# A change to a kernel

A Trainium2 kernel in raw Bass. Each change is traced through the code before it is run; then its result is given, and at the end why.

## The inputs

The reference program's inputs, by name, type and shape:

~~~text
x: float32 [128, 128, 128]
adj: float32 [128, 128, 128]
L0_gnn_W: float32 [128, 128]
L0_gnn_b: float32 [128]
L0_gnn_alpha: float32 [1]
L0_ffn_gamma: float32 [128]
L0_ffn_beta: float32 [128]
L0_ffn_Wr: float32 [128, 8]
L0_ffn_br: float32 [8]
L0_ffn_W1: float32 [8, 128, 256]
L0_ffn_b1: float32 [8, 256]
L0_ffn_W2: float32 [8, 256, 128]
L0_ffn_b2: float32 [8, 128]
~~~

## The kernel

This version passes the check below.

~~~python
import math
from contextlib import ExitStack
import concourse.bass as bass
from concourse import mybir
F32 = mybir.dt.float32
F32R = mybir.dt.float32r
U32 = mybir.dt.uint32
ALU = mybir.AluOpType
ACT = mybir.ActivationFunctionType
AX = mybir.AxisListType
P = 128
T = 4
N = T * P
EPS = 1e-5
MIN_ALPHA = 1e-10
def after(group, n):
    half, parity = group
    return half + (parity + n) // 2, (parity + n) % 2
def number(group):
    return 2 * group[0] + group[1]
def build(nc, x, adj, W, b, alpha, gamma, beta, Wr, br, W1, b1, W2, b2, out):
    G = x.shape[0] // T
    E = W1.shape[0]
    C = W1.shape[2] // P
    K = E * C
    ROWS = K + E + 2
    HB = 2 * C
    FULL = (2, 4, 6)
    SPLIT = [e for e in range(E) if e not in FULL]
    S = len(SPLIT)
    PAIR = 2
    def exists(group):
        half, parity = group
        return not isinstance(half, int) or 0 <= 2 * half + parity < G
    def count(per_group, group, k):
        return per_group * number(group) + k
    def split_count(group, e):
        return count(S, group, SPLIT.index(e) + 1)
    x_v = x.rearrange("(g t) n f -> g n t f", t=T)
    adj_v = adj.rearrange("(g t) n m -> g n t m", t=T)
    out_v = out.rearrange("(g t) n f -> g n t f", t=T)
    ctx = ExitStack()
    with ctx:
        def sb(name, shape, dt=F32):
            return ctx.enter_context(nc.sbuf_tensor(name, shape, dt))
        def ps(name, shape):
            return ctx.enter_context(nc.psum_tensor(name, shape, F32))
        def sem(name):
            return ctx.enter_context(nc.semaphore(name))
        gates_dram = nc.dram_tensor("gates_scratch", (2, E, T, P), F32, kind="Internal").ap()
        ident = sb("ident", [P, P])
        minus_half = sb("minus_half", [P, 2 * T])
        euler = sb("euler", [P, T])
        iota_e = sb("iota_e", [P, E])
        small_rows = sb("small_rows", [P, P])
        small_cols = sb("small_cols", [P, P])
        b1_col = small_cols[:, 0:K]
        b2_col = small_cols[:, K:K + E]
        gamma_col = small_cols[:, K + E:K + E + 1]
        beta_col = small_cols[:, K + E + 1:K + E + 2]
        W_sb = sb("W_sb", [P, P])
        WT = sb("WT", [P, P])
        bias_bc = sb("bias_bc", [P, P])
        br_bc = sb("br_bc", [P, E])
        alpha_bc = sb("alpha_bc", [P, 1])
        alpha_eff = sb("alpha_eff", [P, 1])
        Wr_sb = sb("Wr_sb", [P, E])
        W2_sb = sb("W2_sb", [P, K * P])
        W1_hi = sb("W1_hi", [P, K * P], F32R)
        W1_lo = sb("W1_lo", [P, K * P], F32R)
        W2_hi = sb("W2_hi", [P, K * P], F32R)
        W2_lo = sb("W2_lo", [P, K * P], F32R)
        xt = sb("xt", [P, 2, T, P])
        at = sb("at", [P, 2, T, P])
        x_stats = sb("x_stats", [P, T, 6])
        x_mv = sb("x_mv", [P, T, 2])
        neg_mean = sb("neg_mean", [P, T])
        deg = sb("deg", [P, T])
        pow_in = sb("pow_in", [P, 2 * T])
        pow_out = sb("pow_out", [P, 2, 2 * T])
        r_d = sb("r_d", [P, T])
        neg_mean_r_d = sb("neg_mean_r_d", [P, T])
        alpha_deg = sb("alpha_deg", [P, T])
        xs = sb("xs", [P, T, P])
        a2 = sb("a2", [P, T, P])
        a2T = sb("a2T", [P, N])
        hT = sb("hT", [P, N])
        xb = sb("xb", [P, T, P])
        x1 = sb("x1", [P, 2, T, P])
        x1_stats = sb("x1_stats", [P, T, 6])
        x1_mv = sb("x1_mv", [P, T, 2])
        var2 = sb("var2", [P, T])
        neg_mean2 = sb("neg_mean2", [P, T])
        s2 = sb("s2", [P, T])
        neg_mean_s2 = sb("neg_mean_s2", [P, T])
        xc = sb("xc", [P, T, P])
        xn = sb("xn", [P, N])
        x_hi = sb("x_hi", [P, 2, N], F32R)
        x_lo = sb("x_lo", [P, 2, N], F32R)
        logits = sb("logits", [P, T, E])
        top_v = sb("top_v", [P, T, 8])
        top_i = sb("top_i", [P, T, 8], U32)
        gap = sb("gap", [P, T])
        z = sb("z", [P, T])
        z1 = sb("z1", [P, T])
        g12 = sb("g12", [P, T, 2])
        hot = sb("hot", [P, T, 2, E])
        hot_g = sb("hot_g", [P, T, 2, E])
        gates = sb("gates", [P, P])
        gatesT = sb("gatesT", [P, P])
        gate_bc = sb("gate_bc", [P, 2, E, N])
        W1_sb = gate_bc[:, 1].rearrange("p e n -> p (e n)")[:, 0:K * P]
        h32 = sb("h32", [P, 4, C, N])
        h_hi = sb("h_hi", [P, 4, C, N], F32R)
        h_lo = sb("h_lo", [P, 4, C, N], F32R)
        gated = sb("gated", [P, 2, N])
        acc = sb("acc", [P, 2, N])
        out_sb = sb("out_sb", [P, 2, T, P])
        ps_h = [ps(f"ps_h{k}", [P, N]) for k in range(HB)]
        ps_y = [ps(f"ps_y{k}", [P, N]) for k in range(2)]
        ps_a = ps("ps_a", [P, N])
        ps_b = ps("ps_b", [P, N])
        small_loaded, alpha_loaded = sem("small_loaded"), sem("alpha_loaded")
        w1_loaded, w2_loaded = sem("w1_loaded"), sem("w2_loaded")
        x_loaded = [sem(f"x_loaded{k}") for k in range(2)]
        adj_loaded = [sem(f"adj_loaded{k}") for k in range(2)]
        zeroed, ident_ready, consts_ready = sem("zeroed"), sem("ident_ready"), sem("consts_ready")
        setup_ps, setup_sb = sem("setup_ps"), sem("setup_sb")
        w_hi_done, w_split = sem("w_hi_done"), sem("w_split")
        alpha_ready = sem("alpha_ready")
        x_stats_ready, x_mv_ready = sem("x_stats_ready"), sem("x_mv_ready")
        deg_ready, pow_in_ready, pow_out_ready = sem("deg_ready"), sem("pow_in_ready"), sem("pow_out_ready")
        r_d_ready, scales_ready = sem("r_d_ready"), sem("scales_ready")
        xs_ready, a2_ready, xb_ready = sem("xs_ready"), sem("a2_ready"), sem("xb_ready")
        a2T_ps, a2T_ready = sem("a2T_ps"), sem("a2T_ready")
        hT_ps, hT_ready = sem("hT_ps"), sem("hT_ready")
        conv_ps, x1_ready = sem("conv_ps"), sem("x1_ready")
        x1_stats_ready, x1_mv_ready = sem("x1_stats_ready"), sem("x1_mv_ready")
        s2_scale_ready = sem("s2_scale_ready")
        var2_ready, s2_ready, xc_ready = sem("var2_ready"), sem("s2_ready"), sem("xc_ready")
        xcT_ps, xn_ready, x_hi_ready, x_lo_ready = sem("xcT_ps"), sem("xn_ready"), sem("x_hi_ready"), sem("x_lo_ready")
        logits_ps, logits_ready = sem("logits_ps"), sem("logits_ready")
        top_v_ready, top_ready = sem("top_v_ready"), sem("top_ready")
        z_ready, z1_ready, g1_ready, g2_ready = sem("z_ready"), sem("z1_ready"), sem("g1_ready"), sem("g2_ready")
        hot_ready, hot_g_ready, gates_ready = sem("hot_ready"), sem("hot_g_ready"), sem("gates_ready")
        gatesT_ps, gatesT_ready = sem("gatesT_ps"), sem("gatesT_ready")
        gates_stored = sem("gates_stored")
        gate_loaded = [sem(f"gate_loaded{k}") for k in range(E // PAIR)]
        hidden_ps, gelu_done = sem("hidden_ps"), sem("gelu_done")
        h_hi_ready, h_lo_ready = sem("h_hi_ready"), sem("h_lo_ready")
        y_ps, gated_ready, acc_ready = sem("y_ps"), sem("gated_ready"), sem("acc_ready")
        yT_ps, out_ready = sem("yT_ps"), sem("out_ready")
        stored = [sem(f"stored{k}") for k in range(2)]
        SMALL_LOADS = 8 * 16
        block = ctx.enter_context(nc.Block())
        def run(eng, start, body):
            start()
            body((0, 0))
            body((0, 1))
            with eng.Fori(1, G // 2 - 1) as half:
                body((half, 0))
                body((half, 1))
            body((G // 2 - 1, 0))
            body((G // 2 - 1, 1))
        @block.sync
        def _(sp):
            def load(g):
                p = g[1]
                if exists(after(g, -2)):
                    sp.wait_ge(xs_ready, count(1, after(g, -2), 1))
                    sp.wait_ge(a2_ready, count(1, after(g, -2), 1))
                    sp.wait_ge(xb_ready, count(1, after(g, -2), 1))
                sp.dma_start(xt[:, p], x_v[number(g)]).then_inc(x_loaded[p], 16)
                sp.dma_start(at[:, p], adj_v[number(g)]).then_inc(adj_loaded[p], 16)
            def spread_gates(g):
                p = g[1]
                sp.wait_ge(gatesT_ready, count(1, g, 1))
                if exists(after(g, -1)):
                    for k in range(E // PAIR):
                        sp.wait_ge(gate_loaded[k], count(16, after(g, -1), 16))
                sp.dma_start(gates_dram[p].rearrange("e t n -> t e n"), gatesT[0:T * E, :]).then_inc(gates_stored, 16)
                sp.wait_ge(gates_stored, count(16, g, 16))
                if exists(after(g, -2)):
                    sp.wait_ge(gated_ready, count(E, after(g, -2), E))
                for k in range(E // PAIR):
                    src = gates_dram[p, PAIR * k:PAIR * (k + 1)].rearrange("e t n -> (e t n)").partition_broadcast(P)
                    sp.dma_start(gate_bc[:, p, PAIR * k:PAIR * (k + 1), :].rearrange("p e n -> p (e n)"), src) \
                        .then_inc(gate_loaded[k], 16)
            def store(g):
                sp.wait_ge(out_ready, count(1, g, 1))
                sp.dma_start(out_v[number(g)], out_sb[:, g[1]]).then_inc(stored[g[1]], 16)
            def start():
                load((0, 0))
                load((0, 1))
                sp.wait_ge(small_loaded, SMALL_LOADS)
                sp.dma_start(W1_sb.rearrange("p (e h) -> p e h", e=E), W1.rearrange("e d h -> d e h")).then_inc(w1_loaded, 16)
                sp.dma_start(W2_sb[:, :].rearrange("p (k o) -> p k o", o=P),
                             W2.rearrange("e (c p) o -> p (e c) o", p=P)).then_inc(w2_loaded, 16)
                spread_gates((0, 0))
            def body(g):
                if exists(after(g, 2)):
                    load(after(g, 2))
                if exists(after(g, -1)):
                    store(after(g, -1))
                if exists(after(g, 1)):
                    spread_gates(after(g, 1))
            run(sp, start, body)
            store((G // 2 - 1, 1))
            for p in range(2):
                sp.wait_ge(stored[p], 16 * (G // 2))
        @block.gpsimd
        def _(pool):
            def degree_pow(g):
                pool.wait_ge(pow_in_ready, count(1, g, 1))
                if exists(after(g, -2)):
                    pool.wait_ge(x1_ready, count(1, after(g, -2), 1))
                nc.gpsimd.tensor_tensor(pow_out[:, g[1], :], pow_in[:, :], minus_half[:, :], ALU.pow) \
                    .then_inc(pow_out_ready, 1)
                if exists(after(g, -1)):
                    pool.wait_ge(xs_ready, count(1, after(g, -1), 1))
                    pool.wait_ge(a2_ready, count(1, after(g, -1), 1))
                pool.wait_ge(pow_out_ready, count(1, g, 1))
                nc.gpsimd.tensor_tensor(r_d[:, :], pow_out[:, g[1], 0:T], pow_out[:, g[1], T:2 * T], ALU.mult) \
                    .then_inc(r_d_ready, 1)
                nc.gpsimd.tensor_scalar(alpha_deg[:, :], pow_in[:, T:2 * T], alpha_eff[:, 0:1], None, ALU.mult)
                pool.wait_ge(r_d_ready, count(1, g, 1))
                nc.gpsimd.tensor_tensor(neg_mean_r_d[:, :], r_d[:, :], neg_mean[:, :], ALU.mult) \
                    .then_inc(scales_ready, 1)
            def add_bias(g):
                pool.wait_ge(x_loaded[g[1]], 16 * g[0] + 16)
                if exists(after(g, -1)):
                    pool.wait_ge(x1_ready, count(1, after(g, -1), 1))
                nc.gpsimd.tensor_tensor(xb[:, :, :], xt[:, g[1]], bias_bc[:, None, :].broadcast_to([P, T, P]), ALU.add) \
                    .then_inc(xb_ready, 1)
            def norm_pow(g):
                if exists(after(g, -1)):
                    pool.wait_ge(xc_ready, count(1, after(g, -1), 1))
                pool.wait_ge(var2_ready, count(1, g, 1))
                nc.gpsimd.tensor_tensor(s2[:, :], var2[:, :], minus_half[:, 0:T], ALU.pow).then_inc(s2_ready, 1)
                pool.wait_ge(s2_ready, count(1, g, 1))
                nc.gpsimd.tensor_tensor(neg_mean_s2[:, :], s2[:, :], neg_mean2[:, :], ALU.mult) \
                    .then_inc(s2_scale_ready, 1)
            def gate(g):
                pool.wait_ge(top_ready, count(1, g, 1))
                nc.gpsimd.tensor_tensor(z[:, :], euler[:, :], gap[:, :], ALU.pow).then_inc(z_ready, 1)
                pool.wait_ge(consts_ready, 1)
                pool.wait_ge(z_ready, count(1, g, 1))
                nc.gpsimd.tensor_scalar(z1[:, :], z[:, :], 1.0, None, ALU.add).then_inc(z1_ready, 1)
                pool.wait_ge(g1_ready, count(1, g, 1))
                nc.gpsimd.tensor_tensor(g12[:, :, 1], g12[:, :, 0], z[:, :], ALU.mult).then_inc(g2_ready, 1)
                pool.wait_ge(hot_ready, count(1, g, 1))
                pool.wait_ge(g2_ready, count(1, g, 1))
                nc.gpsimd.tensor_tensor(hot_g[:, :, :, :], hot[:, :, :, :],
                                        g12[:, :, :, None].broadcast_to([P, T, 2, E]), ALU.mult).then_inc(hot_g_ready, 1)
                if exists(after(g, -1)):
                    pool.wait_ge(gatesT_ps, count(1, after(g, -1), 1))
                pool.wait_ge(hot_g_ready, count(1, g, 1))
                nc.gpsimd.tensor_tensor(gates[:, 0:T * E].rearrange("p (t e) -> p t e", e=E), hot_g[:, :, 0, :],
                                        hot_g[:, :, 1, :], ALU.add).then_inc(gates_ready, 1)
            def start():
                nc.gpsimd.memset(ident[:, :], 0.0).then_inc(ident_ready, 1)
                nc.gpsimd.memset(small_rows[:, :], 0.0).then_inc(zeroed, 1)
                nc.gpsimd.memset(gates[:, :], 0.0)
                nc.gpsimd.memset(minus_half[:, :], -0.5)
                nc.gpsimd.memset(euler[:, :], math.e)
                nc.gpsimd.iota(iota_e[:, :], [[1, E]], base=0, channel_multiplier=0,
                               allow_small_or_imprecise_dtypes=True).then_inc(consts_ready, 1)
                pool.wait_ge(ident_ready, 1)
                nc.gpsimd.affine_select(out=ident[:, :], in_=ident[:, :], compare_op=ALU.not_equal, fill=1.0,
                                        base=0, pattern=[[-1, P]], channel_multiplier=1).then_inc(ident_ready, 1)
                pool.wait_ge(alpha_loaded, 16)
                nc.gpsimd.tensor_scalar(alpha_eff[:, :], alpha_bc[:, :], MIN_ALPHA, None, ALU.max).then_inc(alpha_ready, 1)
                pool.wait_ge(alpha_ready, 1)
                pool.wait_ge(consts_ready, 1)
                degree_pow((0, 0))
                pool.wait_ge(small_loaded, SMALL_LOADS)
                add_bias((0, 0))
                degree_pow((0, 1))
                norm_pow((0, 0))
                gate((0, 0))
                add_bias((0, 1))
            def body(g):
                if exists(after(g, 1)):
                    norm_pow(after(g, 1))
                if exists(after(g, 2)):
                    degree_pow(after(g, 2))
                if exists(after(g, 1)):
                    gate(after(g, 1))
                if exists(after(g, 2)):
                    add_bias(after(g, 2))
            run(pool, start, body)
        @block.scalar
        def _(act):
            def hidden(g, e):
                if e >= 4 or exists(after(g, -1)):
                    act.wait_ge(y_ps, count(E, g, e - 3))
                for c in range(C):
                    k = C * e + c
                    act.wait_ge(hidden_ps, count(K, g, k + 1))
                    nc.scalar.activation(h32[:, e % 4, c, :], ps_h[k % HB][:, :], ACT.Gelu, bias=b1_col[:, k:k + 1]) \
                        .then_inc(gelu_done, 1)
            def head(g, e):
                if e in SPLIT:
                    act.wait_ge(gelu_done, count(K, g, C * (e + 1)))
                    nc.scalar.activation(h_hi[:, e % 4], h32[:, e % 4], ACT.Copy).then_inc(h_hi_ready, 1)
            def scale_x(g):
                act.wait_ge(scales_ready, count(1, g, 1))
                if exists(after(g, -1)):
                    act.wait_ge(hT_ps, count(1, after(g, -1), 1))
                for t in range(T):
                    last = nc.scalar.activation(xs[:, t, :], xt[:, g[1], t, :], ACT.Identity,
                                                bias=neg_mean_r_d[:, t:t + 1], scale=r_d[:, t:t + 1])
                last.then_inc(xs_ready, 1)
            def scale_x1(g):
                act.wait_ge(s2_scale_ready, count(1, g, 1))
                if exists(after(g, -1)):
                    act.wait_ge(xcT_ps, count(1, after(g, -1), 1))
                for t in range(T):
                    last = nc.scalar.activation(xc[:, t, :], x1[:, g[1], t, :], ACT.Identity,
                                                bias=neg_mean_s2[:, t:t + 1], scale=s2[:, t:t + 1])
                last.then_inc(xc_ready, 1)
            def evacuate_a2T(g):
                act.wait_ge(a2T_ps, count(1, g, 1))
                if exists(after(g, -1)):
                    act.wait_ge(hT_ps, count(1, after(g, -1), 1))
                nc.scalar.activation(a2T[:, :], ps_b[:, :], ACT.Copy).then_inc(a2T_ready, 1)
            def evacuate_hT(g):
                act.wait_ge(hT_ps, count(1, g, 1))
                if exists(after(g, -1)):
                    act.wait_ge(conv_ps, count(1, after(g, -1), 1))
                nc.scalar.activation(hT[:, :], ps_b[:, :], ACT.Copy).then_inc(hT_ready, 1)
            def scale_xn(g):
                act.wait_ge(xcT_ps, count(1, g, 1))
                if exists(after(g, -1)):
                    act.wait_ge(logits_ps, count(1, after(g, -1), 1))
                    act.wait_ge(x_lo_ready, count(1, after(g, -1), 1))
                if exists(after(g, -2)):
                    act.wait_ge(hidden_ps, count(K, after(g, -2), K))
                nc.scalar.activation(xn[:, :], ps_a[:, :], ACT.Identity, bias=beta_col, scale=gamma_col) \
                    .then_inc(xn_ready, 1)
                nc.scalar.activation(x_hi[:, g[1], :], ps_a[:, :], ACT.Identity, bias=beta_col, scale=gamma_col) \
                    .then_inc(x_hi_ready, 1)
            def evacuate_gatesT(g):
                act.wait_ge(gatesT_ps, count(1, g, 1))
                if exists(after(g, -1)):
                    act.wait_ge(gates_stored, count(16, after(g, -1), 16))
                nc.scalar.activation(gatesT[:, :], ps_a[:, 0:P], ACT.Copy).then_inc(gatesT_ready, 1)
            def weights_hi(loaded, w, hi):
                act.wait_ge(loaded, 16)
                nc.scalar.activation(hi[:, :], w, ACT.Copy).then_inc(w_hi_done, 1)
            def start():
                act.dma_start(alpha_bc[:, :], alpha.partition_broadcast(P)).then_inc(alpha_loaded, 16)
                act.dma_start(W_sb[:, :], W).then_inc(small_loaded, 16)
                act.wait_ge(zeroed, 1)
                act.dma_start(small_rows[0:K, :], b1.rearrange("e (c p) -> (e c) p", p=P)).then_inc(small_loaded, 16)
                act.dma_start(small_rows[K:K + E, :], b2).then_inc(small_loaded, 16)
                act.dma_start(small_rows[K + E:K + E + 1, :], gamma.partition_broadcast(1)).then_inc(small_loaded, 16)
                act.dma_start(small_rows[K + E + 1:ROWS, :], beta.partition_broadcast(1)).then_inc(small_loaded, 16)
                act.dma_start(bias_bc[:, :], b.partition_broadcast(P)).then_inc(small_loaded, 16)
                act.dma_start(Wr_sb[:, :], Wr).then_inc(small_loaded, 16)
                act.dma_start(br_bc[:, :], br.partition_broadcast(P)).then_inc(small_loaded, 16)
                act.wait_ge(consts_ready, 1)
                nc.scalar.activation(h32[:, 0, 0, 0:T], euler[:, :], ACT.Gelu)
                scale_x((0, 0))
                evacuate_a2T((0, 0))
                act.wait_ge(setup_ps, 1)
                nc.scalar.activation(small_cols[:, :], ps_a[:, 0:P], ACT.Copy)
                nc.scalar.activation(WT[:, :], ps_a[:, P:2 * P], ACT.Copy).then_inc(setup_sb, 1)
                evacuate_hT((0, 0))
                weights_hi(w1_loaded, W1_sb, W1_hi)
                weights_hi(w2_loaded, W2_sb[:, :], W2_hi)
                act.wait_ge(setup_sb, 1)
                scale_x1((0, 0))
                scale_xn((0, 0))
                scale_x((0, 1))
                hidden((0, 0), 0)
                head((0, 0), 0)
                hidden((0, 0), 1)
                evacuate_gatesT((0, 0))
                evacuate_a2T((0, 1))
                head((0, 0), 1)
            def body(g):
                nxt = after(g, 1)
                for s in range(E):
                    to_g, to_e = (g, s + 2) if s + 2 < E else (nxt, s + 2 - E)
                    if s == 6 and exists(nxt):
                        evacuate_gatesT(nxt)
                    if exists(to_g):
                        hidden(to_g, to_e)
                    if s == 3 and exists(nxt):
                        scale_xn(nxt)
                    if exists(to_g):
                        head(to_g, to_e)
                    if s == 0 and exists(nxt):
                        evacuate_hT(nxt)
                    if s == 2 and exists(nxt):
                        scale_x1(nxt)
                    if s == 6 and exists(after(g, 2)):
                        scale_x(after(g, 2))
                    if s == 7 and exists(after(g, 2)):
                        evacuate_a2T(after(g, 2))
            run(act, start, body)
        @block.vector
        def _(dve):
            def weights_lo(loaded, n, w, hi, lo):
                dve.wait_ge(loaded, 16)
                dve.wait_ge(w_hi_done, n)
                nc.vector.tensor_tensor(lo[:, :], w, hi[:, :].bitcast(F32), ALU.subtract).then_inc(w_split, 1)
            def front_stats(g):
                p = g[1]
                dve.wait_ge(x_loaded[p], 16 * g[0] + 16)
                for t in range(T):
                    last = nc.vector.bn_stats(x_stats[:, t, :], xt[:, p, t, :])
                last.then_inc(x_stats_ready, 1)
                dve.wait_ge(adj_loaded[p], 16 * g[0] + 16)
                dve.wait_ge(x_stats_ready, count(1, g, 1))
                nc.vector.reduce_sum(deg[:, :], at[:, p], AX.X).then_inc(deg_ready, 1)
                for t in range(T):
                    last = nc.vector.bn_aggr(x_mv[:, t, :], x_stats[:, t, :])
                last.then_inc(x_mv_ready, 1)
                dve.wait_ge(deg_ready, count(1, g, 1))
                if exists(after(g, -1)):
                    dve.wait_ge(scales_ready, count(1, after(g, -1), 1))
                nc.vector.scalar_tensor_tensor(pow_in[:, T:2 * T], deg[:, :], 0.0, deg[:, :], ALU.is_equal, ALU.add)
                dve.wait_ge(x_mv_ready, count(1, g, 1))
                nc.vector.tensor_scalar(neg_mean[:, :], x_mv[:, :, 0], -1.0, None, ALU.mult)
                nc.vector.tensor_scalar(pow_in[:, 0:T], x_mv[:, :, 1], EPS, None, ALU.add).then_inc(pow_in_ready, 1)
            def front_scale(g):
                p = g[1]
                dve.wait_ge(scales_ready, count(1, g, 1))
                if exists(after(g, -1)):
                    dve.wait_ge(a2T_ps, count(1, after(g, -1), 1))
                for t in range(T):
                    last = nc.vector.scalar_tensor_tensor(a2[:, t, :], ident[:, :], alpha_deg[:, t:t + 1],
                                                          at[:, p, t, :], ALU.mult, ALU.add)
                last.then_inc(a2_ready, 1)
            def residual(g):
                p = g[1]
                dve.wait_ge(xb_ready, count(1, g, 1))
                if exists(after(g, -2)):
                    dve.wait_ge(out_ready, count(1, after(g, -2), 1))
                dve.wait_ge(conv_ps, count(1, g, 1))
                for t in range(T):
                    last = nc.vector.scalar_tensor_tensor(x1[:, p, t, :], ps_b[:, t * P:(t + 1) * P],
                                                          pow_out[:, p, T + t:T + t + 1], xb[:, t, :],
                                                          ALU.mult, ALU.add)
                last.then_inc(x1_ready, 1)
                dve.wait_ge(x1_ready, count(1, g, 1))
                for t in range(T):
                    last = nc.vector.bn_stats(x1_stats[:, t, :], x1[:, p, t, :])
                last.then_inc(x1_stats_ready, 1)
                dve.wait_ge(ident_ready, 2)
                dve.wait_ge(x1_stats_ready, count(1, g, 1))
                for t in range(T):
                    last = nc.vector.bn_aggr(x1_mv[:, t, :], x1_stats[:, t, :])
                last.then_inc(x1_mv_ready, 1)
                dve.wait_ge(x1_mv_ready, count(1, g, 1))
                if exists(after(g, -1)):
                    dve.wait_ge(s2_scale_ready, count(1, after(g, -1), 1))
                nc.vector.tensor_scalar(neg_mean2[:, :], x1_mv[:, :, 0], -1.0, None, ALU.mult)
                nc.vector.tensor_scalar(var2[:, :], x1_mv[:, :, 1], 1.0 + EPS, EPS * EPS, ALU.mult, ALU.add) \
                    .then_inc(var2_ready, 1)
            def split_x(g):
                dve.wait_ge(x_hi_ready, count(1, g, 1))
                dve.wait_ge(xn_ready, count(1, g, 1))
                if exists(after(g, -2)):
                    dve.wait_ge(hidden_ps, count(K, after(g, -2), K))
                nc.vector.tensor_tensor(x_lo[:, g[1], :], xn[:, :], x_hi[:, g[1], :].bitcast(F32), ALU.subtract) \
                    .then_inc(x_lo_ready, 1)
            def top_two(g):
                dve.wait_ge(logits_ps, count(1, g, 1))
                nc.vector.tensor_tensor(logits[:, :, :], ps_b[:, 0:T * E].rearrange("p (t e) -> p t e", e=E),
                                        br_bc[:, None, :].broadcast_to([P, T, E]), ALU.add).then_inc(logits_ready, 1)
                dve.wait_ge(ident_ready, 2)
                dve.wait_ge(logits_ready, count(1, g, 1))
                if exists(after(g, -1)):
                    dve.wait_ge(z_ready, count(1, after(g, -1), 1))
                for t in range(T):
                    last = nc.vector.max(top_v[:, t, :], logits[:, t, :])
                last.then_inc(top_v_ready, 1)
                dve.wait_ge(top_v_ready, count(1, g, 1))
                nc.vector.tensor_tensor(gap[:, :], top_v[:, :, 1], top_v[:, :, 0], ALU.subtract)
                for t in range(T):
                    last = nc.vector.max_index(top_i[:, t, :], top_v[:, t, :], logits[:, t, :])
                last.then_inc(top_ready, 1)
                dve.wait_ge(top_ready, count(1, g, 1))
                if exists(after(g, -1)):
                    dve.wait_ge(hot_g_ready, count(1, after(g, -1), 1))
                nc.vector.tensor_tensor(hot[:, :, :, :], iota_e[:, None, None, :].broadcast_to([P, T, 2, E]),
                                        top_i[:, :, 0:2, None].broadcast_to([P, T, 2, E]), ALU.is_equal) \
                    .then_inc(hot_ready, 1)
            def gate_reciprocal(g):
                dve.wait_ge(z1_ready, count(1, g, 1))
                if exists(after(g, -1)):
                    dve.wait_ge(hot_g_ready, count(1, after(g, -1), 1))
                nc.vector.reciprocal(g12[:, :, 0], z1[:, :]).then_inc(g1_ready, 1)
            def split_h(g, e):
                dve.wait_ge(h_hi_ready, split_count(g, e))
                if e >= 4 or exists(after(g, -1)):
                    dve.wait_ge(y_ps, count(E, g, e - 3))
                nc.vector.tensor_tensor(h_lo[:, e % 4], h32[:, e % 4], h_hi[:, e % 4].bitcast(F32), ALU.subtract) \
                    .then_inc(h_lo_ready, 1)
            def gate_y(g, e):
                dve.wait_ge(y_ps, count(E, g, e + 1))
                if e % PAIR == 0:
                    dve.wait_ge(gate_loaded[e // PAIR], count(16, g, 16))
                if e == 0:
                    to = acc[:, g[1], :]
                    if exists(after(g, -2)):
                        dve.wait_ge(yT_ps, count(1, after(g, -2), 1))
                else:
                    to = gated[:, e % 2, :]
                    if e > 2 or exists(after(g, -1)):
                        dve.wait_ge(acc_ready, count(E - 1, g, max(e - 2, 0)))
                nc.vector.scalar_tensor_tensor(to, ps_y[e % 2][:, :], b2_col[:, e:e + 1], gate_bc[:, g[1], e, :],
                                               ALU.add, ALU.mult).then_inc(gated_ready, 1)
            def accumulate(g, e):
                dve.wait_ge(gated_ready, count(E, g, e + 1))
                if e > 1:
                    dve.wait_ge(acc_ready, count(E - 1, g, e - 1))
                nc.vector.tensor_tensor(acc[:, g[1], :], acc[:, g[1], :], gated[:, e % 2, :], ALU.add) \
                    .then_inc(acc_ready, 1)
            def finish(g):
                dve.wait_ge(yT_ps, count(1, g, 1))
                if exists(after(g, -2)):
                    dve.wait_ge(stored[g[1]], 16 * g[0])
                nc.vector.tensor_tensor(out_sb[:, g[1]], ps_a[:, :].rearrange("p (t f) -> p t f", t=T), x1[:, g[1]],
                                        ALU.add).then_inc(out_ready, 1)
            def start():
                dve.wait_ge(ident_ready, 2)
                dve.wait_ge(consts_ready, 1)
                front_stats((0, 0))
                front_scale((0, 0))
                front_stats((0, 1))
                residual((0, 0))
                weights_lo(w1_loaded, 1, W1_sb, W1_hi, W1_lo)
                weights_lo(w2_loaded, 2, W2_sb[:, :], W2_hi, W2_lo)
                dve.wait_ge(small_loaded, SMALL_LOADS)
                split_x((0, 0))
                top_two((0, 0))
                front_scale((0, 1))
                gate_reciprocal((0, 0))
                dve.wait_ge(setup_sb, 1)
                if 0 in SPLIT:
                    split_h((0, 0), 0)
            def body(g):
                before, nxt = after(g, -1), after(g, 1)
                for s in range(E):
                    last_g, last_e = (g, s - 1) if s else (before, E - 1)
                    next_g, next_e = (g, s + 1) if s + 1 < E else (nxt, 0)
                    if s == 1 and exists(before):
                        finish(before)
                    if exists(last_g):
                        gate_y(last_g, last_e)
                    if s == 4 and exists(nxt):
                        top_two(nxt)
                    if exists(next_g) and next_e in SPLIT:
                        split_h(next_g, next_e)
                    if s == 1 and exists(nxt):
                        residual(nxt)
                    if s == 3 and exists(after(g, 2)):
                        front_stats(after(g, 2))
                    if s == 4 and exists(nxt):
                        split_x(nxt)
                        gate_reciprocal(nxt)
                    if exists(last_g) and last_e > 0:
                        accumulate(last_g, last_e)
                    if s == 5 and exists(after(g, 2)):
                        front_scale(after(g, 2))
            run(dve, start, body)
            last = (G // 2 - 1, 1)
            gate_y(last, E - 1)
            accumulate(last, E - 1)
            finish(last)
        @block.tensor
        def _(pe):
            def layer1(g, e):
                p = g[1]
                if e == 0:
                    pe.wait_ge(x_hi_ready, count(1, g, 1))
                    pe.wait_ge(x_lo_ready, count(1, g, 1))
                for c in range(C):
                    k = C * e + c
                    if k >= HB or exists(after(g, -1)):
                        pe.wait_ge(gelu_done, count(K, g, k - HB + 1))
                    w = slice(k * P, (k + 1) * P)
                    bank = ps_h[k % HB][:, :]
                    nc.tensor.matmul(bank, W1_hi[:, w], x_hi[:, p, :], start=True, stop=False)
                    nc.tensor.matmul(bank, W1_hi[:, w], x_lo[:, p, :], start=False, stop=False)
                    nc.tensor.matmul(bank, W1_lo[:, w], x_hi[:, p, :], start=False, stop=True).then_inc(hidden_ps, 1)
            def layer2(g, e):
                bank = ps_y[e % 2][:, :]
                w = [slice(k * P, (k + 1) * P) for k in range(C * e, C * (e + 1))]
                if e >= 2 or exists(after(g, -1)):
                    pe.wait_ge(gated_ready, count(E, g, e - 1))
                if e in FULL:
                    pe.wait_ge(gelu_done, count(K, g, C * (e + 1)))
                    for c in range(C):
                        last = nc.tensor.matmul(bank, W2_sb[:, w[c]], h32[:, e % 4, c, :], start=(c == 0),
                                                stop=(c == C - 1))
                else:
                    pe.wait_ge(h_hi_ready, split_count(g, e))
                    for c in range(C):
                        nc.tensor.matmul(bank, W2_hi[:, w[c]], h_hi[:, e % 4, c, :], start=(c == 0), stop=False)
                        nc.tensor.matmul(bank, W2_lo[:, w[c]], h_hi[:, e % 4, c, :], start=False, stop=False)
                    pe.wait_ge(h_lo_ready, split_count(g, e))
                    for c in range(C):
                        last = nc.tensor.matmul(bank, W2_hi[:, w[c]], h_lo[:, e % 4, c, :], start=False,
                                                stop=(c == C - 1))
                last.then_inc(y_ps, 1)
            def transpose_a2(g):
                pe.wait_ge(a2_ready, count(1, g, 1))
                if exists(after(g, -1)):
                    pe.wait_ge(logits_ready, count(1, after(g, -1), 1))
                for t in range(T):
                    last = nc.tensor.transpose(ps_b[:, t * P:(t + 1) * P], a2[:, t, :], ident[:, :])
                last.then_inc(a2T_ps, 1)
            def convolve(g):
                pe.wait_ge(xs_ready, count(1, g, 1))
                pe.wait_ge(a2T_ready, count(1, g, 1))
                for t in range(T):
                    c = slice(t * P, (t + 1) * P)
                    last = nc.tensor.matmul(ps_b[:, c], xs[:, t, :], a2T[:, c], start=True, stop=True)
                last.then_inc(hT_ps, 1)
            def project(g):
                pe.wait_ge(hT_ready, count(1, g, 1))
                for t in range(T):
                    c = slice(t * P, (t + 1) * P)
                    last = nc.tensor.matmul(ps_b[:, c], hT[:, c], WT[:, :], start=True, stop=True)
                last.then_inc(conv_ps, 1)
            def transpose_xc(g):
                pe.wait_ge(xc_ready, count(1, g, 1))
                for t in range(T):
                    last = nc.tensor.transpose(ps_a[:, t * P:(t + 1) * P], xc[:, t, :], ident[:, :])
                last.then_inc(xcT_ps, 1)
            def route(g):
                pe.wait_ge(xn_ready, count(1, g, 1))
                pe.wait_ge(x1_ready, count(1, g, 1))
                for t in range(T):
                    last = nc.tensor.matmul(ps_b[:, t * E:(t + 1) * E], xn[:, t * P:(t + 1) * P], Wr_sb[:, :],
                                            start=True, stop=True)
                last.then_inc(logits_ps, 1)
            def transpose_gates(g):
                pe.wait_ge(gates_ready, count(1, g, 1))
                pe.wait_ge(x_hi_ready, count(1, g, 1))
                nc.tensor.transpose(ps_a[:, 0:P], gates[:, :], ident[:, :]).then_inc(gatesT_ps, 1)
            def transpose_y(g):
                pe.wait_ge(acc_ready, count(E - 1, g, E - 1))
                if exists(after(g, 1)):
                    pe.wait_ge(gatesT_ready, count(1, after(g, 1), 1))
                else:
                    pe.wait_ge(out_ready, count(1, after(g, -1), 1))
                for t in range(T):
                    c = slice(t * P, (t + 1) * P)
                    last = nc.tensor.transpose(ps_a[:, c], acc[:, g[1], c], ident[:, :])
                last.then_inc(yT_ps, 1)
            def keep_warm(n):
                for _ in range(n):
                    nc.tensor.matmul(ps_y[0][:, 0:P], ident[:, :], ident[:, :], start=True, stop=True)
            def start():
                pe.wait_ge(ident_ready, 2)
                keep_warm(22)
                transpose_a2((0, 0))
                pe.wait_ge(small_loaded, SMALL_LOADS)
                nc.tensor.transpose(ps_a[:, 0:P], small_rows[:, :], ident[:, :])
                nc.tensor.transpose(ps_a[:, P:2 * P], W_sb[:, :], ident[:, :]).then_inc(setup_ps, 1)
                convolve((0, 0))
                pe.wait_ge(setup_sb, 1)
                project((0, 0))
                keep_warm(28)
                transpose_xc((0, 0))
                keep_warm(3)
                route((0, 0))
                keep_warm(3)
                pe.wait_ge(w_split, 2)
                layer1((0, 0), 0)
                layer1((0, 0), 1)
                transpose_a2((0, 1))
                transpose_gates((0, 0))
            def body(g):
                before, nxt = after(g, -1), after(g, 1)
                for s in range(E):
                    if s + 2 < E:
                        layer1(g, s + 2)
                    elif exists(nxt):
                        layer1(nxt, s + 2 - E)
                    if s == 1 and exists(before):
                        transpose_y(before)
                    if s == 1 and exists(nxt):
                        project(nxt)
                    if s == 4 and exists(nxt):
                        route(nxt)
                    if s == 6 and exists(nxt):
                        transpose_gates(nxt)
                    layer2(g, s)
                    steps = {0: convolve, 3: transpose_xc}
                    if s in steps and exists(nxt):
                        steps[s](nxt)
                    if s == 7 and exists(after(g, 2)):
                        transpose_a2(after(g, 2))
            run(pe, start, body)
            transpose_y((G // 2 - 1, 1))
_INS = ['x', 'adj', 'L0_gnn_W', 'L0_gnn_b', 'L0_gnn_alpha', 'L0_ffn_gamma', 'L0_ffn_beta', 'L0_ffn_Wr', 'L0_ffn_br',
        'L0_ffn_W1', 'L0_ffn_b1', 'L0_ffn_W2', 'L0_ffn_b2']
def kernel(**inputs):
    import numpy as _np
    import concourse.bacc as _bacc
    from concourse import mybir as _mybir
    from concourse.bass_utils import run_bass_kernel_spmd as _run
    nc = _bacc.Bacc("TRN2", target_bir_lowering=False, num_devices=1)
    arrays, args = {}, []
    for name in _INS:
        a = _np.ascontiguousarray(inputs[name])
        arrays[f"in_{name}_dram"] = a
        args.append(nc.dram_tensor(f"in_{name}_dram", a.shape, _mybir.dt.from_np(a.dtype), kind="ExternalInput").ap())
    shape = inputs['x'].shape
    args.append(nc.dram_tensor("out_0_dram", shape, _mybir.dt.float32, kind="ExternalOutput").ap())
    build(nc, *args)
    r = _run(nc, [arrays], core_ids=[0])
    return r.results[0]["out_0_dram"]
~~~

## The check

Each version is built for the chip and then run in the instruction-level simulator with its race detector on. The run must end, and the outputs must be finite and agree with the reference within bounds. A version can fail by a data race, a semaphore race, a deadlock, NaN or inf, wrong values, a read of memory that it has not written, or a refusal by the build. The simulator fills memory that was never written with NaN and refuses most reads of bytes that still belong to an earlier tile.

## Change 1, to the kernel above

~~~diff
--- before.py
+++ after.py
@@ -5,6 +5,7 @@
 F32 = mybir.dt.float32
 F32R = mybir.dt.float32r
 U32 = mybir.dt.uint32
+BF16 = mybir.dt.bfloat16
 ALU = mybir.AluOpType
 ACT = mybir.ActivationFunctionType
 AX = mybir.AxisListType
@@ -47,6 +48,8 @@
             return ctx.enter_context(nc.psum_tensor(name, shape, F32))
         def sem(name):
             return ctx.enter_context(nc.semaphore(name))
+        CAP = x.shape[0] * P
+        lists = nc.dram_tensor("expert_lists", (E * CAP, P), F32, kind="Internal").ap()
         gates_dram = nc.dram_tensor("gates_scratch", (2, E, T, P), F32, kind="Internal").ap()
         ident = sb("ident", [P, P])
         minus_half = sb("minus_half", [P, 2 * T])
@@ -110,6 +113,20 @@
         gatesT = sb("gatesT", [P, P])
         gate_bc = sb("gate_bc", [P, 2, E, N])
         W1_sb = gate_bc[:, 1].rearrange("p e n -> p (e n)")[:, 0:K * P]
+        before_f = sb("before_f", [P, P])
+        before_me = sb("before_me", [P, P], BF16)
+        ones_bf = sb("ones_bf", [P, P], BF16)
+        list_base = sb("list_base", [P, E])
+        picked = sb("picked", [P, T, E], BF16)
+        run_f = sb("run_f", [P, E])
+        run_bf = sb("run_bf", [P, E], BF16)
+        group_sum = sb("group_sum", [P, E])
+        place = sb("place", [P, T, E])
+        place_hot = sb("place_hot", [P, T, 2, E])
+        row_f = sb("row_f", [P, T, 2])
+        row_no = sb("row_no", [P, T, 2], U32)
+        rows_in = sb("rows_in", [P, T, 2, P])
+        mark = sb("mark", [P, 4])
         h32 = sb("h32", [P, 4, C, N])
         h_hi = sb("h_hi", [P, 4, C, N], F32R)
         h_lo = sb("h_lo", [P, 4, C, N], F32R)
@@ -149,6 +166,12 @@
         hidden_ps, gelu_done = sem("hidden_ps"), sem("gelu_done")
         h_hi_ready, h_lo_ready = sem("h_hi_ready"), sem("h_lo_ready")
         y_ps, gated_ready, acc_ready = sem("y_ps"), sem("gated_ready"), sem("acc_ready")
+        before_ready, list_base_ready, run_zeroed = sem("before_ready"), sem("list_base_ready"), sem("run_zeroed")
+        picked_ready, group_sum_ready, run_ready = sem("picked_ready"), sem("group_sum_ready"), sem("run_ready")
+        run_bf_ready, rank_ps, place_ready = sem("run_bf_ready"), sem("rank_ps"), sem("place_ready")
+        place_hot_ready, row_no_ready = sem("place_hot_ready"), sem("row_no_ready")
+        row_f_ready = sem("row_f_ready")
+        rows_sent, rows_back = sem("rows_sent"), sem("rows_back")
         yT_ps, out_ready = sem("yT_ps"), sem("out_ready")
         stored = [sem(f"stored{k}") for k in range(2)]
         SMALL_LOADS = 8 * 16
@@ -257,7 +280,38 @@
                 pool.wait_ge(hot_g_ready, count(1, g, 1))
                 nc.gpsimd.tensor_tensor(gates[:, 0:T * E].rearrange("p (t e) -> p t e", e=E), hot_g[:, :, 0, :],
                                         hot_g[:, :, 1, :], ALU.add).then_inc(gates_ready, 1)
+            def dispatch(g):
+                pool.wait_ge(row_no_ready, count(1, g, 1))
+                pool.wait_ge(xc_ready, count(1, g, 1))
+                for t in range(T):
+                    for k in range(2):
+                        nc.gpsimd.indirect_dma_start(
+                            out=lists[:, :], out_offset=bass.IndirectOffsetOnAxis(ap=row_no[:, t, k:k + 1], axis=0),
+                            in_=xc[:, t, :], in_offset=None).then_inc(rows_sent, 16)
+                nc.gpsimd.memset(mark[:, :], 0.0)
+            def read_back(g):
+                pool.wait_ge(rows_sent, count(2 * T * 16, g, 2 * T * 16))
+                if exists(after(g, -1)):
+                    pool.wait_ge(rows_back, count(2 * T * 16, after(g, -1), 2 * T * 16))
+                for t in range(T):
+                    for k in range(2):
+                        nc.gpsimd.indirect_dma_start(
+                            out=rows_in[:, t, k, :], out_offset=None, in_=lists[:, :],
+                            in_offset=bass.IndirectOffsetOnAxis(ap=row_no[:, t, k:k + 1], axis=0)) \
+                            .then_inc(rows_back, 16)
+                nc.gpsimd.memset(mark[:, :], 0.0)
             def start():
+                nc.gpsimd.memset(run_f[:, :], 0.0).then_inc(run_zeroed, 1)
+                nc.gpsimd.memset(run_bf[:, :], 0.0).then_inc(run_bf_ready, 1)
+                nc.gpsimd.memset(before_f[:, :], 1.0).then_inc(before_ready, 1)
+                nc.gpsimd.memset(ones_bf[:, :], 1.0)
+                nc.gpsimd.iota(list_base[:, :], [[CAP, E]], base=0, channel_multiplier=0,
+                               allow_small_or_imprecise_dtypes=True).then_inc(list_base_ready, 1)
+                pool.wait_ge(before_ready, 1)
+                nc.gpsimd.affine_select(out=before_f[:, :], in_=before_f[:, :], compare_op=ALU.is_gt, fill=0.0,
+                                        base=0, pattern=[[1, P]], channel_multiplier=-1).then_inc(before_ready, 1)
+                pool.wait_ge(before_ready, 2)
+                nc.gpsimd.tensor_copy(before_me[:, :], before_f[:, :]).then_inc(before_ready, 1)
                 nc.gpsimd.memset(ident[:, :], 0.0).then_inc(ident_ready, 1)
                 nc.gpsimd.memset(small_rows[:, :], 0.0).then_inc(zeroed, 1)
                 nc.gpsimd.memset(gates[:, :], 0.0)
@@ -279,6 +333,8 @@
                 norm_pow((0, 0))
                 gate((0, 0))
                 add_bias((0, 1))
+                dispatch((0, 0))
+                read_back((0, 0))
             def body(g):
                 if exists(after(g, 1)):
                     norm_pow(after(g, 1))
@@ -288,7 +344,11 @@
                     gate(after(g, 1))
                 if exists(after(g, 2)):
                     add_bias(after(g, 2))
+                if exists(after(g, 1)):
+                    dispatch(after(g, 1))
+                    read_back(after(g, 1))
             run(pool, start, body)
+            pool.wait_ge(rows_back, 2 * T * 16 * G)
         @block.scalar
         def _(act):
             def hidden(g, e):
@@ -315,6 +375,7 @@
                 act.wait_ge(s2_scale_ready, count(1, g, 1))
                 if exists(after(g, -1)):
                     act.wait_ge(xcT_ps, count(1, after(g, -1), 1))
+                    act.wait_ge(rows_sent, count(2 * T * 16, after(g, -1), 2 * T * 16))
                 for t in range(T):
                     last = nc.scalar.activation(xc[:, t, :], x1[:, g[1], t, :], ACT.Identity,
                                                 bias=neg_mean_s2[:, t:t + 1], scale=s2[:, t:t + 1])
@@ -489,6 +550,34 @@
                 nc.vector.tensor_tensor(hot[:, :, :, :], iota_e[:, None, None, :].broadcast_to([P, T, 2, E]),
                                         top_i[:, :, 0:2, None].broadcast_to([P, T, 2, E]), ALU.is_equal) \
                     .then_inc(hot_ready, 1)
+            def picks(g):
+                dve.wait_ge(hot_ready, count(1, g, 1))
+                if exists(after(g, -1)):
+                    dve.wait_ge(rank_ps, count(1, after(g, -1), 1))
+                nc.vector.tensor_tensor(picked[:, :, :], hot[:, :, 0, :], hot[:, :, 1, :], ALU.add).then_inc(picked_ready, 1)
+            def places(g):
+                dve.wait_ge(rank_ps, count(1, g, 1))
+                dve.wait_ge(list_base_ready, 1)
+                nc.vector.tensor_tensor(place[:, :, :], ps_a[:, P:P + T * E].rearrange("p (t e) -> p t e", e=E),
+                                        list_base[:, None, :].broadcast_to([P, T, E]), ALU.add).then_inc(place_ready, 1)
+                nc.vector.reduce_sum(group_sum[:, :], picked[:, :, :].rearrange("p t e -> p e t"), AX.X) \
+                    .then_inc(group_sum_ready, 1)
+                dve.wait_ge(place_ready, count(1, g, 1))
+                nc.vector.tensor_tensor(place_hot[:, :, :, :], hot[:, :, :, :],
+                                        place[:, :, None, :].broadcast_to([P, T, 2, E]), ALU.mult).then_inc(place_hot_ready, 1)
+                dve.wait_ge(group_sum_ready, count(1, g, 1))
+                dve.wait_ge(run_zeroed, 1)
+                if exists(after(g, -1)):
+                    dve.wait_ge(run_ready, count(1, after(g, -1), 1))
+                nc.vector.tensor_tensor(run_f[:, :], run_f[:, :], group_sum[:, :], ALU.add).then_inc(run_ready, 1)
+                dve.wait_ge(place_hot_ready, count(1, g, 1))
+                if exists(after(g, -1)):
+                    dve.wait_ge(rows_back, count(2 * T * 16, after(g, -1), 2 * T * 16))
+                nc.vector.reduce_sum(row_f[:, :, :], place_hot[:, :, :, :], AX.X).then_inc(row_f_ready, 1)
+                dve.wait_ge(row_f_ready, count(1, g, 1))
+                nc.vector.tensor_copy(row_no[:, :, :], row_f[:, :, :]).then_inc(row_no_ready, 1)
+                dve.wait_ge(run_ready, count(1, g, 1))
+                nc.vector.tensor_copy(run_bf[:, :], run_f[:, :]).then_inc(run_bf_ready, 1)
             def gate_reciprocal(g):
                 dve.wait_ge(z1_ready, count(1, g, 1))
                 if exists(after(g, -1)):
@@ -538,11 +627,13 @@
                 dve.wait_ge(small_loaded, SMALL_LOADS)
                 split_x((0, 0))
                 top_two((0, 0))
+                picks((0, 0))
                 front_scale((0, 1))
                 gate_reciprocal((0, 0))
                 dve.wait_ge(setup_sb, 1)
                 if 0 in SPLIT:
                     split_h((0, 0), 0)
+                places((0, 0))
             def body(g):
                 before, nxt = after(g, -1), after(g, 1)
                 for s in range(E):
@@ -563,6 +654,9 @@
                     if s == 4 and exists(nxt):
                         split_x(nxt)
                         gate_reciprocal(nxt)
+                        picks(nxt)
+                    if s == 7 and exists(nxt):
+                        places(nxt)
                     if exists(last_g) and last_e > 0:
                         accumulate(last_g, last_e)
                     if s == 5 and exists(after(g, 2)):
@@ -640,6 +734,18 @@
                     last = nc.tensor.matmul(ps_b[:, t * E:(t + 1) * E], xn[:, t * P:(t + 1) * P], Wr_sb[:, :],
                                             start=True, stop=True)
                 last.then_inc(logits_ps, 1)
+            def rank(g):
+                pe.wait_ge(picked_ready, count(1, g, 1))
+                pe.wait_ge(run_bf_ready, count(1, g, 1))
+                pe.wait_ge(before_ready, 3)
+                pe.wait_ge(x_hi_ready, count(1, g, 1))
+                at_ = [ps_a[:, P + t * E:P + (t + 1) * E] for t in range(T)]
+                for t in range(T):
+                    nc.tensor.matmul(at_[t], before_me[:, :], picked[:, t, :], start=True, stop=False)
+                    for u in range(t):
+                        nc.tensor.matmul(at_[t], ones_bf[:, :], picked[:, u, :], start=False, stop=False)
+                    last = nc.tensor.matmul(at_[t], ones_bf[:, :], run_bf[:, :], start=False, stop=True)
+                last.then_inc(rank_ps, 1)
             def transpose_gates(g):
                 pe.wait_ge(gates_ready, count(1, g, 1))
                 pe.wait_ge(x_hi_ready, count(1, g, 1))
@@ -648,6 +754,7 @@
                 pe.wait_ge(acc_ready, count(E - 1, g, E - 1))
                 if exists(after(g, 1)):
                     pe.wait_ge(gatesT_ready, count(1, after(g, 1), 1))
+                    pe.wait_ge(place_ready, count(1, after(g, 1), 1))
                 else:
                     pe.wait_ge(out_ready, count(1, after(g, -1), 1))
                 for t in range(T):
@@ -676,6 +783,7 @@
                 layer1((0, 0), 0)
                 layer1((0, 0), 1)
                 transpose_a2((0, 1))
+                rank((0, 0))
                 transpose_gates((0, 0))
             def body(g):
                 before, nxt = after(g, -1), after(g, 1)
@@ -691,6 +799,7 @@
                     if s == 4 and exists(nxt):
                         route(nxt)
                     if s == 6 and exists(nxt):
+                        rank(nxt)
                         transpose_gates(nxt)
                     layer2(g, s)
                     steps = {0: convolve, 3: transpose_xc}
~~~

### Trace

1. The diff in order:
- BF16 is defined.
- CAP and the DRAM tensor `lists`, (E*CAP, P), are added.
- About 5.6 KiB per partition of new SBUF tensors is added, `rows_in` being 4 KiB of it.
- New semaphores are added, among them `picked_ready`, `run_bf_ready`, `rank_ps`, `place_ready`, `row_no_ready`, `rows_sent` and `rows_back`.
- Pool gains `dispatch` (8 scatters), `read_back` (8 gathers), setup memsets and a final wait.
- ACT `scale_x1` gains a wait on `rows_sent`.
- DVE gains `picks` and `places`; `places` reads `ps_a[:, P:P+T*E]`.
- PE gains `rank`, which writes `ps_a` columns 128 to 159. `transpose_y` gains a wait on `place_ready`.

2. Sizes. Eight PSUM banks of 2 KiB (HB + 2 + 2 = 8) give C = 2; E = 8 and K = 16. No PSUM is added. The large SBUF tensors sum to about 172 KiB, and the growth brings that to about 178 KiB, well under the roughly 208 KiB usable. Closed.

3. Operand legality. `rank` multiplies bf16 by bf16 (`before_me`, `ones_bf`, `picked`, `run_bf`) into fp32 PSUM. `place` has one PSUM input and one SBUF input. Pool touches only SBUF and DRAM. Indirect DMA is issued from gpsimd, where the Trainium skill puts it. `run_f` on a partition grows by at most T = 4 per group, so its bf16 copy stays exact to 256 for up to 64 groups. `lists` and `rows_in` do not feed `out`, so rounding would matter only to an address.

4. First writers. `run_bf` is zeroed by Pool with `run_bf_ready` = 1, and `run_f` with `run_zeroed`. `ones_bf` has no increment of its own, but the later `tensor_copy` raises `before_ready` to 3. Each Q7 core takes Pool instructions in order, so completion of that copy on all cores covers `ones_bf`. `rank` waits for 3. The gather reads only rows that the same group's scatters wrote, after `rows_sent` reaches 128*(g+1). Closed.

5. Can `run_bf_ready` be met by the wrong increment? `rank(0)` waits for 1, from the Pool memset. The first DVE increment follows `rank_ps` 1, so it needs `rank(0)` to have completed. `rank(1)` waits for 2, which is memset plus `places(0)`. The sequence is forced, so this closes.

6. DMA counts. Eight DMAs share `rows_sent`, which the skill warns about for intermediate counts. All waits are for the full total, 128 at g = 0 and 256 at g = 1. `dispatch(g+1)` comes after `read_back(g)`, whose first line waits for every scatter of g. Likewise `read_back(g)` waits for `rows_back` of g-1. The final wait is 128*G. Closed.

7. Do scatters or gathers collide on data? `xc` is protected by `act.wait_ge(rows_sent, ...)`. `row_no` is rewritten only after `rows_back` of the previous group, and that also orders the next scatters after the gathers from `lists`. The eight scatters of one group are unordered among themselves. Their rows differ: a rank within an expert is unique, and the two choices are different experts. A detector working on actual addresses finds no overlap; one taking all of `lists` as written would report one. The code does not settle which applies.

8. Deadlock, middle trip, body(g). DVE `picks(nxt)` runs at s=4. PE `rank(nxt)` at s=6 needs that, plus `run_bf_ready` from `places(g)` in the previous body. DVE `places(nxt)` at s=7 needs `rank_ps` and `rows_back` of g, and Pool issued the latter at the end of body(g-1). Pool's `dispatch(nxt)` follows `degree_pow(after(g, 2))`, so DVE's `front_scale` at s=5 is not blocked behind it. `scale_x1(nxt)` needs `rows_sent` of g, already under way. In the last bodies the `exists` guards match on all engines. No cycle.

9. DVE reuse. `picked` is rewritten after `rank_ps` of the previous group. `place_hot`, `group_sum` and `row_f` each have their semaphore waited for before the consumer. `hot` is read by `place_hot`, whose completion is awaited in the same `places`. Closed.

10. Bank `ps_a` is 512 fp32, exactly one bank. `rank` and `transpose_gates` write different columns of it. In start, PE runs `rank((0, 0))` then `transpose_gates((0, 0))`. The latter waits on:
`pe.wait_ge(gates_ready, count(1, g, 1))` and `pe.wait_ge(x_hi_ready, count(1, g, 1))`.
DVE `places` waits on `rank_ps`, then reads `ps_a[:, P:P + T * E]`. Does anything put the read before the transpose, or after it?
`gates_ready` = 1 comes from Pool `gate((0, 0))`, needing `top_ready`, `g1_ready` and `hot_ready`, all raised without `places`. In the other direction, `rank_ps` is raised before the transpose. The preceding DVE wait in `split_h((0, 0), 0)` is for `h_hi_ready` = 1. In ACT's start, `head((0, 0), 0)` precedes `evacuate_gatesT((0, 0))`, so that wait gives nothing about the transpose. The transpose write and the DVE read are unordered.

11. The same start also lets ACT `evacuate_gatesT` read `ps_a[:, 0:P]` while DVE reads columns 128 to 159. The PSUM page states that any two of PE, ACT and DVE on one bank and quadrant at once collide, disjoint columns and read against read included. Rank completion releases DVE just as PE can begin the next transpose, if gates are ready; PE has run `layer1` twice by then, so they may well be.

12. Does the loop have the same gap? In body(g), DVE runs `split_h(nxt, 0)` before `places(nxt)`, and ACT runs `evacuate_gatesT(nxt)` before `head(nxt, 0)`. So `h_hi_ready` orders the read after both. Later, `transpose_y` waits for `place_ready`. The loop closes; only the first group is exposed. In `rank` itself, each `start=True` clears bits only after the previous column group has finished, so sums hold.

13. Forecast: the first fault is the bank conflict on `ps_a` in start, between `transpose_gates((0, 0))` or `evacuate_gatesT((0, 0))` and the read in `places((0, 0))`. It lacks any ordering edge, though a checker limited to overlapping bytes would not see it. The eight unordered scatters are a secondary possibility in the same class. Values of `out` otherwise hold.

Verdict before the run: it fails with a data race (chance of passing: 36 in 100).

### Result

The version failed with a data race.

~~~text
PsumBankConflict: PSUM bank conflict (core 0): DVE READ(ps_a) and the earlier PE WRITE(ps_a) both use PSUM bank 6, partitions 0-31, and nothing orders them: the earlier instruction is PE instruction #109 and engine DVE is only synchronized with PE instructions through #108.
Prior Instruction I-2634 :  PE Matmult wait:S[x_hi_ready]>=1 out=[dt.float32@ps_a_set:[[512, 128], [1, 128]]] in=[dt.float32@ident_set:[[128, 128], [1, 128]], dt.float32@gates_set:[[128, 128], [1, 128]]] start_tensor_calc=True stop_tensor_calc=True is_transpose=True tile_size=(128, 128) tile_position=(0, 0)  update:S[gatesT_ps]++1
Current Instruction I-1512 : DVE TensorTensor wait:S[list_base_ready]>=1 out=[dt.float32@place_set:[[32, 128], [1, 32]]] in=[dt.float32@ps_a_set+128:[[512, 128], [1, 32]], dt.float32@list_base_set:[[8, 128], [0, 4], [1, 8]]] op=AluOpType.add  update:S[place_ready]++1
~~~

## Why change 1 failed

Another version passed the same check. Against the failing version (the hunks that bear on the fault; 4 others are left out):

~~~diff
--- before.py
+++ after.py
@@ -738,7 +743,7 @@
                 pe.wait_ge(picked_ready, count(1, g, 1))
                 pe.wait_ge(run_bf_ready, count(1, g, 1))
                 pe.wait_ge(before_ready, 3)
-                pe.wait_ge(x_hi_ready, count(1, g, 1))
+                pe.wait_ge(gatesT_ready, count(1, g, 1))
                 at_ = [ps_a[:, P + t * E:P + (t + 1) * E] for t in range(T)]
                 for t in range(T):
                     nc.tensor.matmul(at_[t], before_me[:, :], picked[:, t, :], start=True, stop=False)
@@ -783,8 +788,8 @@
                 layer1((0, 0), 0)
                 layer1((0, 0), 1)
                 transpose_a2((0, 1))
+                transpose_gates((0, 0))
                 rank((0, 0))
-                transpose_gates((0, 0))
             def body(g):
                 before, nxt = after(g, -1), after(g, 1)
                 for s in range(E):
@@ -799,8 +804,9 @@
                     if s == 4 and exists(nxt):
                         route(nxt)
                     if s == 6 and exists(nxt):
+                        transpose_gates(nxt)
+                    if s == 7 and exists(nxt):
                         rank(nxt)
-                        transpose_gates(nxt)
                     layer2(g, s)
                     steps = {0: convolve, 3: transpose_xc}
                     if s in steps and exists(nxt):
~~~

The message pairs `transpose_gates((0, 0))` on PE with the first read in `places((0, 0))` on DVE. In PE's start, `rank((0, 0))` is followed directly by `transpose_gates((0, 0))`. Counting PE instructions: 78 before `layer1`, 12 in the two `layer1` calls, 4 in `transpose_a2((0, 1))` and 14 in `rank` give #108. The transpose is #109.

DVE's only edge to the late PE work is `dve.wait_ge(rank_ps, count(1, g, 1))`, so it is ordered after #108 only. The transpose waits for `gates_ready` and `x_hi_ready`; neither depends on `places`. So the transpose may write columns 0 to 127 of `ps_a` while DVE reads columns 128 to 159 of the same bank. The original kernel had no `places`, hence no such reader.

Rule, from the message and the PSUM skill page: two engines conflict by bank and quadrant, not by bytes.

The repair cures it. In start `transpose_gates((0, 0))` now precedes `rank((0, 0))`, and `rank` waits for `gatesT_ready`. So `rank_ps` follows both the transpose and ACT's evacuation. The loop order is swapped too, since otherwise `rank(nxt)` would wait for a transpose queued behind it.

A chip would be harmed if the two overlap: the page gives `PSUM_COLLISION` and wrong data for disjoint columns too.

The trace in hindsight. The cause was reached. Step 10 decided it: `rank_ps` is raised before the transpose, and the wait in `split_h((0, 0), 0)` gives nothing about the transpose. The message's #108 and #109 match that order exactly.



The result settles the doubt in step 13 about a checker "limited to overlapping bytes": it objected on the bank and partitions 0-31. The second pair, ACT's evacuation against the DVE read (step 11), was not reported; the passing version lacks it, because `rank` waits for `gatesT_ready`.

The scatter doubt of step 7 is not settled by what is printed: the message names only the bank conflict, and four hunks of the passing version are left out.

To carry over. When a new reader shares a PSUM bank with existing writers, check every access to that bank and quadrant in the start section as well as in the loop. A semaphore raised by one PE instruction does not order a reader against the PE write issued after it, even in disjoint columns.
